# A change to a kernel

A Trainium2 kernel in raw Bass. Each change is traced through the code before it is run; then its result is given, and at the end why.

## The inputs

From the reference program:

~~~python
kernel_name = 'mk_xattn_seq_d1_seqx_r4_cb2d96'
~~~

The reference program's inputs, by name, type and shape:

~~~text
x: float32 [16, 512, 256]
ctx_1024: float32 [16, 1601, 256]
L0_xattn_Wq: float32 [256, 256]
L0_xattn_bq: float32 [256]
L0_xattn_Wk: float32 [256, 256]
L0_xattn_bk: float32 [256]
L0_xattn_Wv: float32 [256, 256]
L0_xattn_bv: float32 [256]
L0_xattn_Wo: float32 [256, 256]
L0_xattn_bo: float32 [256]
L0_xattn_W1: float32 [256, 1024]
L0_xattn_b1: float32 [1024]
L0_xattn_W2: float32 [1024, 256]
L0_xattn_b2: float32 [256]
L0_xattn_ln_q_g: float32 [256]
L0_xattn_ln_q_b: float32 [256]
L0_xattn_ln_ff_g: float32 [256]
L0_xattn_ln_ff_b: float32 [256]
~~~

## The kernel

This version passes the check below. Parts that the changes do not touch are left out, as marked.

~~~python
import itertools
from contextlib import ExitStack
import concourse.bass as bass
from concourse import mybir
F32 = mybir.dt.float32
BF16 = mybir.dt.bfloat16
I32 = mybir.dt.int32
ACT = mybir.ActivationFunctionType
ALU = mybir.AluOpType
AX = mybir.AxisListType
P = 128
B, LQ, D = 16, 512, 256
LK = 1601
H, DH = 16, 16
FF = 1024
EPS = 1e-5
KC = D // P
FM = FF // P
KT = (LK + P - 1) // P
LAST = LK - (KT - 1) * P
CHUNK = 512
NCH = (LK + CHUNK - 1) // CHUNK
QT = LQ // P
HH = H // 2
UNITS = KT * 2
BLOCK = 32
RUN = BLOCK * KC
BLOCKS = (LK + BLOCK - 1) // BLOCK
PROBS = 3
PARTS = 3
K_ROWS = (0, 0, 0, 1, 1, 2)
Q_ROWS = (0, 1, 2, 0, 1, 0)
STACK = 16 * len(K_ROWS)
ROWS = STACK + PARTS
VH = DH + 1
VW = VH * HH
# ... lines 37 to 44 stand in the diff
    return P if t < KT - 1 else LAST
def width(c):
    return min(CHUNK, LK - c * CHUNK)
def tiles_in(c):
    return range(4 * c, min(4 * c + 4, KT))
FINISHING = ("wo", "h", "w1", "w2")
BOTH = (
    [("v", (1, 0)), ("v", (1, 1)), ("wo", 0), ("v", (1, 2)), ("v", (1, 3)), ("h", 0), ("wo", 1), ("w1", (0, 0)),
     ("w1", (0, 1)), ("turn", 0), ("w1", (0, 2))],
    [("w1", (0, 3))] + [("k", (0, c)) for c in range(4)]
    + [("x", 0), ("x", 1), ("q", 0), ("turn", 0), ("w2", (0, 0))],
    [("w2", (0, 1)), ("v", (0, 0)), ("h", 1), ("v", (0, 1)), ("w1", (1, 0)), ("v", (0, 2)), ("w1", (1, 1)),
     ("v", (0, 3)), ("k", (1, 0)), ("turn", 0), ("k", (1, 1))],
    [("k", (1, 2)), ("k", (1, 3)), ("w1", (1, 2)), ("q", 1), ("w1", (1, 3)), ("w2", (1, 0)), ("w2", (1, 1)),
# ... lines 59 to 85 left out
LAST_BATCH = (BOTH[0],) + tuple(kept(q, lambda kind: kind in FINISHING + ("turn",)) for q in (1, 2)) \
    + (kept(3, lambda kind: kind in FINISHING),)
PER_BATCH = sum(map(len, BOTH))
PROLOGUE = ([(0, "k", c) for c in range(NCH)] + [(0, "x", 0), (0, "x", 1), (0, "q", 0)] + [(0, "v", c) for c in range(NCH)]
            + [(1, "k", c) for c in range(NCH)] + [(1, "q", 0)])
OPENING_RING = 4
# ... lines 92 to 98 stand in the diff
LATE_RING = 3
def starts(first, quarters):
    return [first + sum(map(len, quarters[:q])) for q in range(4)]
def half_of(kind, arg):
    return arg if kind in ("k", "v") else (arg, 0) if kind == "q" else (None, arg)
def batch_of(b, kind, arg):
    return b - 1 if kind in FINISHING else b if kind == "v" and arg[0] == 1 else b + 1
def products(kind, arg):
    if kind == "v":
        return [(t, kc) for t in tiles_in(arg) for kc in range(KC)]
    first, second = {"turn": (QT, 1), "x": (QT, 1), "k": (1, KC), "q": (1, KC), "wo": (2, 2), "h": (KC, 2), "w1": (2, KC), "w2": (1, FM)}[kind]
# ... lines 110 to 120 left out
TAIL = width(NCH - 1)
M_STEPS = [step for r in range(M_ROWS) for step in [(r, c) for c in range(NCH - 1)] + [(r, None)] * (r % 4 == 3)]
# ... lines 123 to 133 left out
def maxima(b, q, slot):
    ahead, m = (1, EARLY + slot) if slot < OWN else (2, slot - OWN)
    if isinstance(b, int) and b == B - 1 and q + ahead >= 4:
# ... lines 137 to 160 left out
def xattn_kernel(nc, x, ctx, wq, bq, wk, bk, wv, bv, wo, bo, w1, b1, w2, b2, gq, cq, gf, cf, out):
    with ExitStack() as stack:
# ... lines 163 to 173 left out
        bq_c = sb("bq_c", [P, KC])
        bk_c = sb("bk_c", [P, KC])
# ... lines 176 to 178 left out
        gq_c, cq_c, gf_c, cf_c = (sb(n, [P, KC]) for n in ("gq_c", "cq_c", "gf_c", "cf_c"))
# ... lines 180 to 188 left out
        q_parts = sb("q_parts", [P, PARTS, LQ], BF16)
        k_stack = [sb(f"k_stack{s}", [ROWS, HH, LK], BF16) for s in range(2)]
        q_stack = [sb(f"q_stack{s}", [ROWS, HH, LQ], BF16) for s in range(2)]
# ... lines 192 to 198 left out
        o_sb = sb("o_sb", [P, LQ])
        denom = sb("denom", [P, LQ])
        inverse = sb("inverse", [P, LQ // 32, 3])
        attT = sb("attT", [P, 2, LQ])
        stats = sb("stats", [P, QT, 6])
        moments = sb("moments", [P, QT, 2])
        rstd, half_var, newton = (sb(n, [P, QT]) for n in ("rstd", "half_var", "newton"))
        resid = [sb(f"resid{i}", [P, 2, D]) for i in range(2)]
# ... lines 207 to 211 left out
        o_ps = stack.enter_context(nc.psum_tensor("o_ps", [P, LQ], F32))
        side = stack.enter_context(nc.psum_tensor("side", [P, CHUNK], F32))
        rows_ps = stack.enter_context(nc.psum_tensor("rows_ps", [P, 2, CHUNK], F32))
# ... lines 215 to 221 left out
        hT_of, ffT_of, h_of = [hT, late_hT], [ffT, late_ff], [h_nat, late_h]
# ... lines 223 to 239 left out
        loaded_first = sem("loaded_first")
        loaded_second = sem("loaded_second")
        loaded_output = sem("loaded_output")
        opened = [sem(f"opened_{n}") for n in ("k", "q")]
# ... lines 244 to 249 left out
        ones_set = sem("ones_set")
        beside_set = sem("beside_set")
        stack_ones = sem("stack_ones")
# ... lines 253 to 257 left out
        h_guessed = sem("h_guessed")
# ... lines 259 to 266 left out
        split = sem("split")
# ... lines 268 to 274 left out
        inverted = sem("inverted")
        att_ready = sem("att_ready")
# ... lines 277 to 282 left out
        h_ready = sem("h_ready")
# ... lines 284 to 295 left out
        def per_quarter(n, b, q, more):
            return b * (4 * n) + (n * q + more)
        def probs_of(b, q, t):
            return per_quarter(KT, b, q, t) % PROBS
        def walk(eng, prologue, quarter, epilogue, tallies=()):
            prologue()
            for q, c in enumerate(starts(BEFORE, FIRST)):
                quarter(0, q, (0, c), FIRST[q])
            for b in range(1, B - 1):
                for q, c in enumerate(starts(LATER, BOTH)):
                    quarter(b, q, (b, c), BOTH[q])
            for q, c in enumerate(starts(LATER, LAST_BATCH)):
                quarter(B - 1, q, (B - 1, c), LAST_BATCH[q])
# ... lines 309 to 318 stand in the diff
            heads = slice(4 * (g % 2), 4 * (g % 2) + 4)
            for slot, part in enumerate(rows):
                first = rows.index(part)
                if slot != first:
                    queue.dma_start(dst[16 * slot:16 * slot + 16, heads, :],
                                    dst[16 * first:16 * first + 16, heads, :]).then_inc(stack_landed[g], 16)
        def column(queue, dst, src, n, landed):
            with nc.allow_non_contiguous_dma(reason="a bias, once"):
                queue.dma_start(dst[:, 0:n], src.rearrange("(c p) -> p c", p=P)).then_inc(landed, 16)
        def load_rows(queue, dst, src, landed):
            for kc in range(KC):
                for p in range(P // BLOCK):
                    first = RUN * p + BLOCK * kc
                    queue.dma_start(dst[BLOCK * p:BLOCK * (p + 1), kc, :], src[first:first + BLOCK, :])\
                        .then_inc(landed, 16)
        block = stack.enter_context(nc.Block())
        @block.sync
        def _(sp):
            def load_ctx(b, c):
                dst, landed, _ = ctx_place(b, c)
                if b == 0 and c == NCH - 1:
                    sp.wait_ge(beside_set, 1)
                elif b > 0:
                    sp.wait_ge(ctx_turned, (b * NCH + c - 1) * KC)
                first, blocks = CHUNK * c, min(CHUNK // BLOCK, (LK - CHUNK * c) // BLOCK)
                left = LK - first - BLOCK * blocks if c == NCH - 1 else 0
                for p in range(P // BLOCK):
                    part, channels = slice(BLOCK * p, BLOCK * (p + 1)), slice(RUN * p, RUN * (p + 1))
                    sp.dma_start(dst[part, 0:RUN * blocks].rearrange("r (j i) -> r j i", i=RUN),
                                 ctx[b, first:first + BLOCK * blocks, channels].rearrange("(j r) i -> r j i", r=BLOCK))\
                        .then_inc(landed, 16)
                    if left:
                        sp.dma_start(dst[BLOCK * p:BLOCK * p + left, RUN * blocks:RUN * (blocks + 1)],
                                     ctx[b, LK - left:LK, channels]).then_inc(landed, 16)
            def load_x(b):
                sp.dma_start(x_nat[:, :, :], x[b].rearrange("(t p) d -> p t d", p=P)).then_inc(x_landed, 16)
            def load_resid(b, hf):
                wait_apart(sp, y_stored[hf], b * 16)
                sp.dma_start(resid[hf][:, :, :], x[b, QH * hf:QH * (hf + 1), :].rearrange("(t p) d -> p t d", p=P))\
                    .then_inc(resid_landed[hf], 16)
            def repeat(b, g):
                wait_apart(sp, placed[g], placed_by(b, g))
                for dst, rows in ((k_stack[g // 2], K_ROWS), (q_stack[g // 2], Q_ROWS)):
                    repeat_parts(sp, dst, rows, g)
            def fill_stacks(b, s):
                wait_apart(sp, scores_ready, per_quarter(UNITS, b, 2 * s - 2, 0))
                wait_apart(sp, split, b * 10 + (5 * s + 4))
                place(sp, k_stack[s], k_parts, K_ROWS, 2 * s)
                wait_apart(sp, split, b * 10 + (5 * s + 5))
                place(sp, q_stack[s], q_parts, Q_ROWS, 2 * s)
                place(sp, k_stack[s], k_parts, K_ROWS, 2 * s + 1)
                repeat(b, 2 * s)
                place(sp, q_stack[s], q_parts, Q_ROWS, 2 * s + 1)
                repeat(b, 2 * s + 1)
            def place_shift(q, start, k):
                wait_apart(sp, side_read, step_value(start, k))
                g = q % 2
                for i in range(PARTS):
                    sp.dma_start(q_stack[q // 2][STACK + i:STACK + i + 1, 4 * g:4 * g + 4, :],
                                 shift_parts[4 * i:4 * i + 4, :])\
                        .then_inc(shift_landed, 16)
            def store_y(b, hf, start, k):
                if start is None:
                    sp.wait_ge(late_added, k)
                else:
                    sp.wait_ge(side_read, step_value(start, k))
                sp.dma_start(out[b, QH * hf:QH * (hf + 1), :].rearrange("(t p) d -> p t d", p=P), resid[hf][:, :, :])\
                    .then_inc(y_stored[hf], 16)
            def prologue():
                load_ctx(0, 0)
                load_x(0)
                for c in range(1, NCH):
                    load_ctx(0, c)
# ... lines 392 to 397 stand in the diff
                    sp.dma_start(dst[:, :], src.partition_broadcast(P)).then_inc(loaded_output, 16)
                for e in range(2):
                    for j in range(4):
                        first = 32 * j + 16 * e
                        rows = wo.rearrange("(g e j d) n -> e j d g n", g=2, e=2, j=4)[e, j]
                        sp.dma_start(wo_sb[first:first + 16, :, :], rows).then_inc(loaded_output, 16)
                        with nc.allow_non_contiguous_dma(reason="a bias, once"):
                            sp.dma_start(bv_col[first:first + 16, :],
# ... lines 406 to 412 stand in the diff
                    sp.dma_start(dst[:, :, :], src.rearrange("(c p) n -> p c n", p=P)).then_inc(loaded, 16)
                for dst, src, n in ((b1_c, b1, FM), (gf_c, gf, KC), (cf_c, cf, KC)):
                    column(sp, dst, src, n, loaded)
                place_shift(0, (0, BEFORE - 1), 0)
                load_ctx(1, 0)
                load_ctx(1, 1)
            def quarter(b, q, start, steps):
                last = isinstance(b, int) and b == B - 1
# ... lines 421 to 425 left out
                if q == 1 and not last:
# ... lines 427 to 429 left out
                if q == 2:
                    if not last:
# ... lines 432 to 434 left out
                if q == 3 and b < B - 2:
# ... lines 436 to 443 left out
            def epilogue(start):
                load_resid(B - 1, 1)
                for hf in range(2):
                    store_y(B - 1, hf, None, LATE_DVE.index(("w2", (hf, 1))) + 1)
                for hf in range(2):
                    sp.wait_ge(y_stored[hf], 16 * B)
            walk(sp, prologue, quarter, epilogue)
        @block.gpsimd
        def _(pool):
            seq = Tally(pool_seq)
            def read_parts(b, s, use):
                n, w = 5 * s + use, width(use) if use < NCH else LQ
                parts, off = (k_parts, CHUNK * use) if use < NCH else (q_parts, 0)
                src, first, second = whole[:, n % 2, 0:w], parts[:, 0, off:off + w], parts[:, 1, off:off + w]
                pool.wait_ge(first_parts, b * 10 + n + 1)
                wait(pool, split, b * 10 + n)
                seq.inc(nc.gpsimd.tensor_tensor(rest[:, 0:w], src, first, ALU.subtract))
                seq.inc(nc.gpsimd.tensor_tensor(second, src, first, ALU.subtract))
                pool.wait_ge(pool_seq, seq.value)
                nc.gpsimd.tensor_tensor(parts[:, 2, off:off + w], rest[:, 0:w], second, ALU.subtract).then_inc(split, 1)
# ... lines 464 to 466 left out
            def normalise(src, dst, tiles, ready, first=0):
                y, v, t = (m[:, first:first + tiles] for m in (rstd, half_var, newton))
                for _ in range(3):
                    follow(nc.gpsimd.tensor_tensor(t, y, y, ALU.mult))
                    follow(nc.gpsimd.tensor_tensor(t, t, v, ALU.mult))
                    follow(nc.gpsimd.tensor_scalar(t, t, 1.5, None, ALU.add))
                    follow(nc.gpsimd.tensor_tensor(y, y, t, ALU.mult))
                for n in range(tiles):
                    last = nc.gpsimd.tensor_scalar(dst[:, n, :], src[:, n, :], moments[:, first + n, 0:1],
                                                   rstd[:, first + n:first + n + 1],
                                                   ALU.subtract, ALU.mult)
                last.then_inc(ready, 1)
# ... lines 479 to 481 left out
            def normalise_sum(b, hf, late=0):
                pool.wait_ge(h_guessed, b * 2 + (hf + 1))
                normalise(resid[hf], h_of[late], 2, h_ready, 2 * late)
            def add_output_bias(b, hf):
                pool.wait_ge(resid_landed[hf], b * 16 + 16)
                nc.gpsimd.tensor_tensor(resid[hf][:, :, :], resid[hf][:, :, :],
                                        bo_row[:, :].unsqueeze(1).broadcast_to((P, 2, D)),
                                        ALU.add).then_inc(resid_ready, 1)
            def add_mlp_bias(b, hf):
                pool.wait_ge(h_ready, b * 2 + (hf + 1))
                nc.gpsimd.tensor_tensor(resid[hf][:, :, :], resid[hf][:, :, :],
                                        b2_row[:, :].unsqueeze(1).broadcast_to((P, 2, D)),
                                        ALU.add).then_inc(mlp_biased, 1)
            def scale_group(b, q):
                pool.wait_ge(inverted, per_quarter(1, b, q, 1))
                if q % 2 == 0:
                    nc.gpsimd.tensor_tensor(attT[:, q // 2, :], o_sb[:, :], denom[:, :], ALU.mult).then_inc(att_ready, 1)
                else:
                    follow(nc.gpsimd.tensor_tensor(o_sb[:, :], o_sb[:, :], denom[:, :], ALU.mult))
                    nc.gpsimd.tensor_tensor(attT[:, q // 2, :], attT[:, q // 2, :], o_sb[:, :], ALU.add)\
                        .then_inc(att_ready, 1)
            def splits(b, steps):
                for kind, arg in steps:
                    if kind in ("k", "q"):
                        s, c = half_of(kind, arg)
                        read_parts(b, s, c if kind == "k" else NCH)
            def prologue():
                pool.memset(ident[:, :], 0.0).then_inc(ident_made, 1)
                pool.wait_ge(ident_made, 1)
                pool.affine_select(out=ident[:, :], in_=ident[:, :], compare_op=ALU.not_equal, fill=1.0, base=0,
                                   pattern=[[-1, P]], channel_multiplier=1).then_inc(ident_made, 1)
                pool.wait_ge(ident_made, 2)
# ... lines 514 to 525 stand in the diff
                pool.wait_ge(bo_made, 1)
                pool.wait_ge(loaded_output, 16 * N_OUTPUT)
            def quarter(b, q, start, steps):
                kinds = steps
                if q == 3:
                    splits(b + 1, steps)
                if q > 0:
                    scale_group(b, q - 1)
                elif not (isinstance(b, int) and b == 0):
                    scale_group(b - 1, 3)
                if ("wo", 0) in kinds:
                    for hf in range(2):
                        add_output_bias(b - 1, hf)
                    for hf in range(2):
                        normalise_sum(b - 1, hf)
                        add_mlp_bias(b - 1, hf)
                if ("x", 0) in kinds:
                    normalise_x(b + 1)
                if q != 3:
                    splits(b + 1, steps)
# ... lines 546 to 554 stand in the diff
        def _(act):
            def halves_step(src, kind, arg, ff, tanh, h):
                if kind == "h":
                    for kc in range(KC):
                        last = nc.scalar.activation(h[:, kc, :], src[:, QH * kc:QH * (kc + 1)], ACT.Identity,
                                                    bias=cf_c[:, kc:kc + 1], scale=gf_c[:, kc:kc + 1])
                    return last
                for half in range(2):
                    m = 2 * arg[1] + half
                    cols = slice(QH * half, QH * (half + 1))
                    nc.scalar.activation(ff[:, m, :], src[:, cols], ACT.Identity, bias=half_b1[:, m:m + 1], scale=0.5)
                    last = nc.scalar.activation(tanh[:, cols], src[:, cols], ACT.Tanh, bias=half_b1[:, m:m + 1], scale=0.5)
                return last
            def late_step(n, kind, arg):
                act.wait_ge(late_ready, LATE.index((kind, arg)) + 1)
                hf = arg if kind == "h" else arg[0]
                turn = 0 if kind == "h" else (4 * arg[0] + arg[1])
                if turn > 1:
                    act.wait_ge(silu_done, (B - 1) * 8 + turn - 1)
                halves_step(late_bank((kind, arg)), kind, arg, ffT_of[hf], late_tanh if turn % 2 else tanh_sb, hT_of[hf])\
                    .then_inc(late_read, 1)
            def side_step(b, s, start, k, kind, arg, bank=None):
                src = side if bank is None else bank
                if kind in ("wo", "w2"):
                    return
                act.wait_ge(side_ready, step_value(start, k))
                if kind == "turn":
                    last = nc.scalar.copy(shift_parts[:, :], src[0:4 * PARTS, :])
                elif kind == "x":
                    last = nc.scalar.activation(qnT[:, arg, :], src[:, :], ACT.Identity, bias=cq_c[:, arg:arg + 1],
                                                scale=gq_c[:, arg:arg + 1])
                elif kind == "h":
                    last = halves_step(src, kind, arg, ffT, tanh_sb, hT)
                elif kind == "v":
                    if arg == 0:
                        wait(act, pv_done, per_quarter(KT, b, 2 * s - 2, 0))
                    tiles, rows = tiles_in(arg), keys_in(tiles_in(arg)[-1])
                    dst = v_sb[s][0:rows, tiles[0]:tiles[-1] + 1, 0:VH * HH].rearrange("p t (h e) -> p t h e", e=VH)
                    last = nc.scalar.copy(dst[:, :, :, 0:DH], src[0:rows, 0:P * len(tiles)].rearrange(
                        "p (t h e) -> p t h e", t=len(tiles), e=DH))
                elif kind in ("k", "q"):
                    use = arg if kind == "k" else NCH
                    n, w = 5 * s + use, width(use) if use < NCH else LQ
                    parts, off = (k_parts, CHUNK * use) if kind == "k" else (q_parts, 0)
                    bias, scale = (bk_c[:, s:s + 1], 1.0) if kind == "k" else (bq_c[:, s:s + 1], 1.0 / DH ** 0.5)
                    if kind == "k" and arg == 0:
                        if s == 1 and isinstance(b, int) and b == 0:
                            act.wait_ge(opened[0], 16 * PLACED // 2)
                        for g in (2 - 2 * s, 3 - 2 * s):
                            wait(act, placed[g], placed_by(b + s - 1, g))
                    wait(act, split, b * 10 + (n - 1))
                    nc.scalar.activation(whole[:, n % 2, 0:w], src[:, 0:w], ACT.Identity, bias=bias, scale=scale)\
# ... lines 607 to 610 left out
                else:
                    hf, m2 = arg
                    for half in range(2):
                        m = 2 * m2 + half
                        last = nc.scalar.activation(ffT[:, m, :], src[:, QH * half:QH * (half + 1)], ACT.Identity,
                                                    bias=half_b1[:, m:m + 1], scale=0.5)
                    last.then_inc(side_read, 1)
# ... lines 618 to 623 left out
                last.then_inc(side_read, 1)
            def copy_group(b, q):
                act.wait_ge(pv_done, per_quarter(KT, b, q, KT))
                wait(act, att_ready, per_quarter(1, b, q, 0))
                nc.scalar.copy(o_sb[:, :], o_ps[:, :]).then_inc(o_copied, 1)
            def exponentials(b, q, u):
                t, pair = u // 2, u % 2
                rows = keys_in(t)
                act.wait_ge(scores_ready, per_quarter(UNITS, b, q, u + 1))
                if pair == 0:
                    wait(act, pv_done, per_quarter(KT, b, q, t + 1 - PROBS))
                nc.scalar.activation(probs[0:rows, probs_of(b, q, t), 2 * LQ * pair:2 * LQ * (pair + 1)],
# ... lines 636 to 644 stand in the diff
                        act.wait_ge(loaded_first, 16 * N_FIRST)
                        nc.scalar.mul(bq_c[:, :], bq_c[:, :], 1.0 / DH ** 0.5).then_inc(setup_done, 1)
                        act.wait_ge(setup_done, 1)
                    if (s, kind, arg) == (0, "v", 0):
                        act.wait_ge(ones_set, 1)
# ... lines 650 to 656 stand in the diff
                side_step(0, 0, (0, n), 0, "turn", 0)
                act.wait_ge(loaded, 16 * N_LOADS)
                nc.scalar.mul(half_b1[:, :], b1_c[:, :], 0.5).then_inc(setup_done, 1)
                act.wait_ge(setup_done, 2)
            def quarter(b, q, start, steps):
                unit, reads = iter(range(UNITS)), iter(chosen(q, steps, ("v", "k", "q", "x", "turn", "h", "w1")))
# ... lines 663 to 676 left out
            def epilogue(start):
                copy_group(B - 1, 3)
# ... lines 679 to 682 left out
        def _(dve):
            seq = Tally(dve_seq)
            def link(ins):
                seq.inc(ins)
                dve.wait_ge(dve_seq, seq.value)
            def take_moments(src, tiles, stage, guessed, free, first=0):
                y, v = (m[:, first:first + tiles] for m in (rstd, half_var))
                if stage == 0:
                    for n in range(tiles):
                        seq.inc(nc.vector.bn_stats(stats[:, first + n, :], src[:, n, :]))
                elif stage == 1:
# ... lines 694 to 696 left out
                    for n in range(tiles):
                        seq.inc(nc.vector.bn_aggr(moments[:, first + n, :], stats[:, first + n, :]))
                else:
                    dve.wait_ge(dve_seq, seq.value)
                    link(nc.vector.tensor_scalar(v, moments[:, first:first + tiles, 1], EPS, None, ALU.add))
                    link(nc.vector.tensor_scalar(y.bitcast(I32), v.bitcast(I32), -0.5, float(0x5F3759DF),
                                                 ALU.mult, ALU.add))
                    nc.vector.tensor_scalar(v, v, -0.5, None, ALU.mult).then_inc(guessed, 1)
            def add_sum(kind, arg, sums):
                if kind == "wo":
                    dst, sums = resid[arg][:, :, :], sums[:, :].rearrange("p (t d) -> p t d", d=D)
                else:
                    dst, sums = resid[arg[0]][:, arg[1], :], sums[:, 0:D]
                return nc.vector.tensor_tensor(dst, sums, dst, ALU.add)
            def add_step(b, start, k, kind, arg):
                hf = arg if kind == "wo" else arg[0]
                dve.wait_ge(side_ready, step_value(start, k))
                if kind == "wo":
# ... lines 715 to 718 left out
            def late_sum(kind, arg):
                hf = arg if kind == "wo" else arg[0]
                dve.wait_ge(late_ready, LATE.index((kind, arg)) + 1)
                if kind == "wo":
                    dve.wait_ge(resid_ready, (B - 1) * 2 + (hf + 1))
                else:
                    dve.wait_ge(mlp_biased, (B - 1) * 2 + (hf + 1))
                add_sum(kind, arg, late_bank((kind, arg))).then_inc(late_added, 1)
            def late_moments(hf):
                dve.wait_ge(late_added, LATE_DVE.index(("wo", hf)) + 1)
                for stage in range(STAGES):
                    take_moments(resid[hf], 2, stage, h_guessed, [] if hf else [(h_ready, (B - 1) * 2)], 2 * hf)
            def late_silu(hf, m2):
                dve.wait_ge(late_read, LATE_ACT.index(("w1", (hf, m2))) + 1)
                z = ffT_of[hf][:, 2 * m2:2 * m2 + 2, :]
                t = (late_tanh if m2 % 2 else tanh_sb[:, :]).rearrange("p (m q) -> p m q", q=QH)
                nc.vector.scalar_tensor_tensor(z, t, 1.0, z, ALU.add, ALU.mult).then_inc(silu_done, 1)
# ... lines 736 to 740 left out
            def finish_silu(b, arg):
# ... lines 742 to 744 left out
                nc.vector.scalar_tensor_tensor(z, tanh_sb[:, :], 1.0, z, ALU.add, ALU.mult).then_inc(silu_done, 1)
            def x_moments(b, stage):
                if stage == 0:
                    dve.wait_ge(x_landed, b * 16 + 16)
                free = [] if isinstance(b, int) and b == 0 else \
                    [(xn_ready, 1)] if isinstance(b, int) and b == 1 else [(h_ready, (b - 1) * 2)]
                take_moments(x_nat, QT, stage, x_guessed, free)
            def split_first(use):
                w, off = (width(use), CHUNK * use) if use < NCH else (LQ, 0)
                src = whole[:, use % 2, 0:w]
                parts = [(k_parts if use < NCH else q_parts)[:, part, off:off + w] for part in range(PARTS)]
                dve.wait_ge(first_parts, use + 1)
                wait(dve, split, use)
                seq.inc(nc.vector.tensor_tensor(rest[:, 0:w], src, parts[0], ALU.subtract))
                seq.inc(nc.vector.tensor_tensor(parts[1], src, parts[0], ALU.subtract))
                dve.wait_ge(dve_seq, seq.value)
                nc.vector.tensor_tensor(parts[2], rest[:, 0:w], parts[1], ALU.subtract).then_inc(split, 1)
            def turn_ctx(b, n, values_made):
                c, kc = divmod(n, KC)
                place, landed, loads = ctx_place(b, c)
                w = BLOCK * ((width(c) + BLOCK - 1) // BLOCK)
                if kc == 0:
                    dve.wait_ge(landed, loads)
                if n == 0 and b > 0:
                    dve.wait_ge(side_ready, values_made)
                nc.vector.transpose(ctxT[:, kc, CHUNK * c:CHUNK * c + w].rearrange("p (j r) -> p j r", r=BLOCK),
                                    place[:, 0:KC * w].rearrange("p (j k i) -> p j k i", k=KC, i=BLOCK)[:, :, kc, :])\
                    .then_inc(ctx_turned, 1)
            def invert_denominators(b, q, stage):
                blocks = denom[:, :].rearrange("p (c r) -> p c r", r=32)
                if stage == 0:
                    dve.wait_ge(o_copied, per_quarter(1, b, q, 1))
                    seq.inc(nc.vector.transpose(denom[:, :], o_sb[:, :]))
                else:
                    dve.wait_ge(dve_seq, seq.value)
                    link(nc.vector.reciprocal(inverse[:, :, 1], blocks[:, :, DH - q % 2]))
                    first = 1 - q % 2
                    nc.vector.transpose(denom[:, :].rearrange("p (c e r) -> p c e r", e=2, r=DH),
                                        inverse[:, :, first:first + 2].unsqueeze(3).broadcast_to((P, LQ // 32, 2, DH)))\
                        .then_inc(inverted, 1)
            def read_rows(b, q, m):
                r, c = M_STEPS[m]
                dve.wait_ge(rows_ready, per_quarter(len(M_STEPS), b, q, m + 1))
                if c is None:
                    dst = chunk_max[:, r - 3:r + 1, NCH - 1]
                    src = rows_ps[:, m % 2, 0:4 * TAIL].rearrange("p (r k) -> p r k", k=TAIL)
                else:
                    dst, src = chunk_max[:, r, c:c + 1], rows_ps[:, m % 2, :]
                nc.vector.tensor_reduce(dst, src, AX.X, ALU.max).then_inc(rows_read, 1)
            def negate_maxima(b, q):
                dve.wait_ge(rows_read, per_quarter(len(M_STEPS), b, q, len(M_STEPS)))
                link(nc.vector.tensor_reduce(neg_max[:, :, :], chunk_max[:, :, :].rearrange("p (t h) c -> p t h c", h=4),
                                             AX.X, ALU.max))
                link(nc.vector.tensor_scalar(neg_max[:, :, :], neg_max[:, :, :], -1.0, None, ALU.mult))
                for part in range(PARTS - 1):
                    link(nc.vector.tensor_copy(neg_parts[:, :, part, :], neg_max[:, :, :]))
                    link(nc.vector.tensor_tensor(neg_max[:, :, :], neg_max[:, :, :], neg_parts[:, :, part, :],
                                                 ALU.subtract))
                nc.vector.tensor_copy(neg_parts[:, :, PARTS - 1, :], neg_max[:, :, :]).then_inc(max_negated, 1)
            def prologue():
                nc.vector.memset(inverse[:, :, :], 0.0)
                nc.vector.memset(neg_parts[:, :, :, :], 0.0)
                for n in range(KC):
# ... lines 808 to 818 stand in the diff
                for m in range(len(M_STEPS)):
                    read_rows(0, 0, m)
                    if m == SPREAD_AT:
                        dve.wait_ge(loaded_output, 16 * N_OUTPUT)
                        dve.wait_ge(bv_spread, 1)
                        for g in range(2):
                            nc.vector.tensor_scalar(probs[:, 0, P * g:P * (g + 1)], ones, bv_col[:, g:g + 1], None,
                                                    ALU.mult).then_inc(bv_spread, 1)
                negate_maxima(0, 0)
                dve.wait_ge(bo_product, 1)
                nc.vector.tensor_tensor(bo_row[:, :], o_ps[:, 0:D], bo_row[:, :], ALU.add).then_inc(bo_made, 1)
            def quarter(b, q, start, steps):
                bm, qm = (b, q + 1) if q < 3 else (b + 1, 0)
                row, stage, x_stage, turn = itertools.count(), iter(range(2)), iter(range(STAGES)), itertools.count()
                silus, sums, adds = (iter(chosen(q, steps, (kind,))) for kind in ("w1", "wo", "w2"))
                moment = itertools.product(chosen(q, steps, ("wo",)), range(STAGES))
                for what in VECTOR[q]:
# ... lines 836 to 845 left out
                    elif what == "n":
                        if bm < B:
                            negate_maxima(bm, qm)
                    elif what == "x":
                        if b < B - 1:
                            x_moments(b + 1, next(x_stage))
                    elif what == "t":
                        if b < B - 1:
                            before = FIRST[0] if b == 0 else BOTH[0]
                            turn_ctx(b + 1, next(turn), step_value(start, before.index(("v", (1, NCH - 1))) - len(before)))
# ... lines 856 to 859 left out
                    elif what == "b":
                        step, n = next(moment)
                        if step:
                            sum_moments(b - 1, start, step[0], step[2], n)
                    else:
# ... lines 865 to 876 stand in the diff
                for kind, arg in LATE_DVE[2:]:
                    late_sum(kind, arg)
            walk(dve, prologue, quarter, epilogue, [(seq, DVE_SEQ_PER_BATCH)])
        @block.tensor
        def _(pe):
            side_bank = side
            def side_product(b, s, start, k, kind, arg, product, n, last, late=False, opening=None):
                i, j = product
                side = late_bank((kind, arg)) if late else side_bank if opening is None else opening_bank(opening)
                hf = 0 if not late else arg[0] if kind in ("w1", "w2") else arg
                if n == 0:
# ... lines 888 to 893 left out
                    elif (kind, arg) in LATE_ACT:
                        wait(pe, late_read, LATE_ACT.index((kind, arg)) + 1 - LATE_RING)
                        if kind == "w1":
                            pe.wait_ge(late_read, LATE_ACT.index(("h", hf)) + 1)
                    if kind == "k" and s == 0:
                        pe.wait_ge(ctx_turned, b * (NCH * KC) + (arg + 1) * KC)
# ... lines 900 to 903 left out
                    elif kind == "wo":
                        pe.wait_ge(att_ready, b * 4 + 4)
                    elif kind == "h":
                        pe.wait_ge(h_ready, b * 2 + (arg + 1))
# ... lines 908 to 915 left out
                elif kind == "k":
                    ins = nc.tensor.matmul(side[:, 0:width(arg)], wk_sb[:, j, P * s:P * (s + 1)],
                                           ctxT[:, j, CHUNK * arg:CHUNK * arg + width(arg)],
                                           start=(j == 0), stop=(j == KC - 1))
                elif kind == "q":
                    ins = nc.tensor.matmul(side[:, :], wq_sb[:, j, P * s:P * (s + 1)], qnT[:, j, :],
                                           start=(j == 0), stop=(j == KC - 1))
                elif kind == "v":
                    rows, t = keys_in(i), i - 4 * arg
                    ins = nc.tensor.matmul(side[0:rows, P * t:P * (t + 1)], ctxT[:, j, P * i:P * i + rows],
                                           wv_sb[:, j, P * s:P * (s + 1)], start=(j == 0), stop=(j == KC - 1))
                elif kind == "wo":
                    q0 = QH * arg + P * i
                    ins = nc.tensor.matmul(side[:, D * i:D * (i + 1)], attT[:, j, q0:q0 + P], wo_sb[:, j, :],
                                           start=(j == 0), stop=(j == 1))
                elif kind == "h":
                    ins = nc.tensor.transpose(side[:, QH * i + P * j:QH * i + P * (j + 1)], h_of[hf][:, j, P * i:P * (i + 1)],
                                              ident[:, :])
                elif kind == "w1":
                    m = 2 * arg[1] + i
                    ins = nc.tensor.matmul(side[:, QH * i:QH * (i + 1)], w1_sb[:, j, P * m:P * (m + 1)], hT_of[hf][:, j, :],
                                           start=(j == 0), stop=(j == KC - 1))
# ... lines 938 to 941 left out
                if last:
# ... lines 943 to 954 left out
            def make_rows(b, q, m):
                r, c = M_STEPS[m]
                s = q // 2
                if m == 0:
                    if isinstance(b, int) and b == q == 0:
                        for landed in opened:
                            pe.wait_ge(landed, 16 * PLACED // 2)
# ... lines 962 to 964 left out
                wait(pe, rows_read, per_quarter(len(M_STEPS), b, q, m - 1))
                for row in [r] if c is not None else range(r - 3, r + 1):
                    t, h = row // 4, 4 * (q % 2) + row % 4
                    k0, w, d0 = (CHUNK * c, CHUNK, 0) if c is not None else (CHUNK * (NCH - 1), TAIL, TAIL * (row - r + 3))
                    last = nc.tensor.matmul(rows_ps[:, m % 2, d0:d0 + w], q_stack[s][0:STACK, h, P * t:P * (t + 1)],
                                            k_stack[s][0:STACK, h, k0:k0 + w], start=True, stop=True)
                last.then_inc(rows_ready, 1)
            def make_scores(b, q, u, n):
                t, s = u // 2, q // 2
                if n == 0:
                    if u == 0:
                        pe.wait_ge(shift_landed, per_quarter(16 * PARTS, b, q, 16 * PARTS))
                    wait(pe, exp_done, per_quarter(UNITS, b, q, u - 1))
                j = 2 * (u % 2) + n
                h = 4 * (q % 2) + j
                ins = nc.tensor.matmul(scores[0:keys_in(t), LQ * j:LQ * (j + 1)],
                                       k_stack[s][:, h, P * t:P * t + keys_in(t)], q_stack[s][:, h, :],
# ... lines 982 to 984 left out
            def multiply_v(b, q, t):
                pe.wait_ge(exp_done, per_quarter(UNITS, b, q, 2 * t + 2))
                if t == 0:
                    wait(pe, o_copied, per_quarter(1, b, q, 0))
                    if isinstance(b, int) and b == q == 0:
                        pe.wait_ge(bo_made, 1)
                rows = keys_in(t)
                for j in range(4):
                    col = VH * (4 * (q % 2) + j) - DH * (q % 2)
                    last = nc.tensor.matmul(o_ps[32 * j:32 * j + 32, :], v_sb[q // 2][0:rows, t, col:col + 32],
                                            probs[0:rows, probs_of(b, q, t), LQ * j:LQ * (j + 1)],
                                            start=(t == 0), stop=(t == KT - 1))
                last.then_inc(pv_done, 1)
            def prologue():
                pe.wait_ge(ident_made, 3)
                m, beside = 0, len(PROLOGUE) - BESIDE_MAXIMA
# ... lines 1001 to 1007 stand in the diff
                        for g in range(2):
                            last = nc.tensor.matmul(o_ps[:, 0:D], probs[:, 0, P * g:P * (g + 1)], wo_sb[:, g, :],
                                                    start=(g == 0), stop=(g == 1))
                        last.then_inc(bo_product, 1)
                    if n >= beside:
                        while m < FIRST_MAXIMA + 5 * (n - beside):
                            make_rows(0, 0, m)
                            m += 1
                        m += 2
                    opening_step(s, n, kind, arg)
# ... lines 1018 to 1024 stand in the diff
                bm, qm = (b, q + 1) if q < 3 else (b + 1, 0)
                score, row, tile, side = iter(range(2 * UNITS)), itertools.count(), iter(range(-1, KT - 1)), \
                    iter(side_products(q, steps))
                for what in TENSOR[q]:
                    if what == "s":
# ... lines 1030 to 1034 left out
                    elif what == "d":
                        todo = next(side)
                        if todo:
                            k, kind, which, product, n, last = todo
                            s, c = half_of(kind, which)
                            b_of = per_quarter(1, bm, qm, 1) if kind == "turn" else batch_of(b, kind, which)
                            side_product(b_of, s, start, k, kind, c, product, n, last)
# ... lines 1042 to 1049 left out
            def epilogue(start):
                multiply_v(B - 1, 3, KT - 1)
                pe.wait_ge(rows_read, B * 4 * len(M_STEPS))
                pe.wait_ge(side_read, step_value(start, -1))
                for kind, arg in LATE:
                    todo = products(kind, arg)
                    for n, product in enumerate(todo):
                        side_product(B - 1, None, None, None, kind, arg, product, n, n == len(todo) - 1, late=True)
            walk(pe, prologue, quarter, epilogue)
_W = "L0_xattn_"
_INS = ["x", "ctx_1024", _W + "Wq", _W + "bq", _W + "Wk", _W + "bk", _W + "Wv", _W + "bv", _W + "Wo", _W + "bo",
        _W + "W1", _W + "b1", _W + "W2", _W + "b2", _W + "ln_q_g", _W + "ln_q_b", _W + "ln_ff_g", _W + "ln_ff_b"]
def kernel(**inputs):
# ... lines 1063 to 1071 left out
    args.append(nc.dram_tensor("out", (B, LQ, D), F32, kind="ExternalOutput").ap())
    xattn_kernel(nc, *args)
    return run_bass_kernel_spmd(nc, [arrays], core_ids=[0]).results[0]["out"]
~~~

## The check

Each version is built for the chip and then run in the instruction-level simulator with its race detector on. The run must end, and the outputs must be finite and agree with the reference within bounds. A version can fail by a data race, a semaphore race, a deadlock, NaN or inf, wrong values, a read of memory that it has not written, or a refusal by the build. The simulator fills memory that was never written with NaN and refuses most reads of bytes that still belong to an earlier tile.

## Change 1, to the kernel above

~~~diff
--- before.py
+++ after.py
@@ -37,8 +37,8 @@
 QH = LQ // 2
 PLACED = 2 * 4 * PARTS
 REPEATED = 2 * (len(K_ROWS) - PARTS)
-N_FIRST = 4 + KC * (P // 32)
-N_SECOND = 1 + KC * (P // 32)
+N_FIRST = 2 + KC * (P // 32)
+N_SECOND = 3 + KC * (P // 32)
 N_OUTPUT = 2 + 16
 N_LOADS = 2 + 3
 def keys_in(t):
@@ -92,7 +92,7 @@
 BESIDE_MAXIMA = NCH + 1
 BEFORE = len(PROLOGUE) + 1
 LATER = BEFORE + sum(map(len, FIRST)) - PER_BATCH
-LATE = ([("wo", 0), ("wo", 1), ("h", 0)] + [("w1", (0, m)) for m in range(4)] + [("h", 1)]
+LATE = ([("wo", 0), ("wo", 1), ("h", 0)] + [("w1", (0, m)) for m in range(3)] + [("h", 1), ("w1", (0, 3))]
         + [("w1", (1, m)) for m in range(4)] + [("w2", (hf, i)) for hf in range(2) for i in range(2)])
 LATE_ACT = [step for step in LATE if step[0] in ("h", "w1")]
 LATE_DVE = [step for step in LATE if step[0] in ("wo", "w2")]
@@ -309,10 +309,10 @@
             epilogue((B - 1, LATER + sum(map(len, LAST_BATCH))))
         def placed_by(b, g):
             return (b + (g > 0)) * (16 * PLACED)
-        def place(queue, dst, src, rows, g, landed=None):
+        def place(queue, dst, src, rows, g, landed=None, heads=range(4)):
             for part in range(PARTS):
                 slot = rows.index(part)
-                for h in range(4 * (g % 2), 4 * (g % 2) + 4):
+                for h in (4 * (g % 2) + j for j in heads):
                     queue.dma_start(dst[16 * slot:16 * slot + 16, h, :], src[16 * h:16 * h + 16, part, :])\
                         .then_inc(placed[g] if landed is None else landed, 16)
         def repeat_parts(queue, dst, rows, g):
@@ -392,6 +392,8 @@
                 load_rows(sp, wv_sb, wv, loaded_second)
                 sp.wait_ge(split, NCH)
                 place(sp, k_stack[0], k_parts, K_ROWS, 0, opened[0])
+                sp.wait_ge(split, NCH + 1)
+                place(sp, q_stack[0], q_parts, Q_ROWS, 0, opened[1], range(2, 4))
                 sp.wait_ge(opened[0], 16 * PLACED // 2)
                 repeat_parts(sp, k_stack[0], K_ROWS, 0)
                 for dst, src in ((bo_row, bo), (b2_row, b2)):
@@ -406,7 +408,6 @@
                                          bv.rearrange("(g e j d) -> e j d g", g=2, e=2, j=4)[e, j])\
                                 .then_inc(loaded_output, 16)
                 place(sp, k_stack[0], k_parts, K_ROWS, 1)
-                sp.wait_ge(split, NCH + 1)
                 place(sp, q_stack[0], q_parts, Q_ROWS, 1)
                 repeat(0, 1)
                 for dst, src in ((w1_sb, w1), (w2_sb, w2)):
@@ -514,12 +515,14 @@
                 pool.tensor_copy(ident_bf[:, :], ident[:, :]).then_inc(ident_made, 1)
                 pool.memset(v_sb[0][:, :, :], 1.0).then_inc(ones_set, 1)
                 pool.memset(ctx_place(0, NCH - 1)[0][:, 2 * RUN:3 * RUN], 0.0).then_inc(beside_set, 1)
+                pool.memset(k_stack[0][STACK:ROWS, :, 0:LK // 2], 1.0).then_inc(stack_ones, 1)
+                pool.wait_ge(stack_ones, 1)
                 normalise_x(0)
                 pool.memset(v_sb[1][:, :, :], 1.0).then_inc(ones_set, 1)
                 pool.wait_ge(ones_set, 2)
                 for s in range(2):
-                    pool.memset(k_stack[s][STACK:ROWS, :, :], 1.0).then_inc(stack_ones, 1)
-                    pool.wait_ge(stack_ones, s + 1)
+                    pool.memset(k_stack[s][STACK:ROWS, :, (0 if s else LK // 2):LK], 1.0).then_inc(stack_ones, 1)
+                    pool.wait_ge(stack_ones, s + 2)
                 for s, kind, arg in PROLOGUE:
                     if s == 1:
                         read_parts(0, s, arg if kind == "k" else NCH)
@@ -546,9 +549,7 @@
             def epilogue(start):
                 for hf in range(2):
                     add_output_bias(B - 1, hf)
-                scale_group(B - 1, 3)
                 for hf in range(2):
-                    normalise_sum(B - 1, hf, hf)
                     add_mlp_bias(B - 1, hf)
             walk(pool, prologue, quarter, epilogue, [(seq, POOL_SEQ_PER_BATCH)])
         @block.scalar
@@ -636,9 +637,11 @@
                                      scores[0:rows, 2 * LQ * pair:2 * LQ * (pair + 1)], ACT.Exp)\
                     .then_inc(exp_done, 1)
             def prologue():
+                for dst, src in ((bk_c, bk), (bq_c, bq)):
+                    column(act, dst, src, KC, loaded_first)
                 load_rows(act, wk_sb, wk, loaded_first)
-                for dst, src in ((bk_c, bk), (bq_c, bq), (gq_c, gq), (cq_c, cq)):
-                    column(act, dst, src, KC, loaded_first)
+                for dst, src in ((gq_c, gq), (cq_c, cq)):
+                    column(act, dst, src, KC, loaded_second)
                 act.dma_start(wq_sb[:, :, :], wq.rearrange("(c p) n -> p c n", p=P)).then_inc(loaded_second, 16)
                 for n, (s, kind, arg) in enumerate(PROLOGUE):
                     if (s, kind, arg) == (0, "k", 0):
@@ -650,7 +653,7 @@
                     side_step(0, s, (0, 0), n, kind, arg, opening_bank(n))
                     if (s, kind) == (0, "q"):
                         act.wait_ge(split, NCH + 1)
-                        place(act, q_stack[0], q_parts, Q_ROWS, 0, opened[1])
+                        place(act, q_stack[0], q_parts, Q_ROWS, 0, opened[1], range(0, 2))
                         act.wait_ge(opened[1], 16 * PLACED // 2)
                         repeat_parts(act, q_stack[0], Q_ROWS, 0)
                 n = len(PROLOGUE)
@@ -808,11 +811,12 @@
                     turn_ctx(0, n, None)
                 for stage in range(STAGES):
                     x_moments(0, stage)
-                for c in range(1, NCH):
-                    for n in range(KC):
-                        turn_ctx(0, KC * c + n, None)
-                    split_first(c - 1)
-                for use in (NCH - 1, NCH):
+                for n in range(KC, 3 * KC):
+                    turn_ctx(0, n, None)
+                split_first(0)
+                for n in range(3 * KC, NCH * KC):
+                    turn_ctx(0, n, None)
+                for use in range(1, NCH + 1):
                     split_first(use)
                 ones = denom[:, 0:P]
                 nc.vector.memset(ones, 1.0).then_inc(bv_spread, 1)
@@ -865,12 +869,30 @@
                         step = next(sums if what == "a" else adds)
                         if step:
                             add_step(b - 1, start, *step)
+            def late_scale():
+                dve.wait_ge(inverted, per_quarter(1, B - 1, 3, 1))
+                link(nc.vector.tensor_tensor(o_sb[:, :], o_sb[:, :], denom[:, :], ALU.mult))
+                nc.vector.tensor_tensor(attT[:, 1, :], attT[:, 1, :], o_sb[:, :], ALU.add).then_inc(att_ready, 1)
+            def late_normalise(hf):
+                y, v, t = (m[:, 2 * hf:2 * hf + 2] for m in (rstd, half_var, newton))
+                dve.wait_ge(h_guessed, (B - 1) * 2 + (hf + 1))
+                for _ in range(3):
+                    link(nc.vector.tensor_tensor(t, y, y, ALU.mult))
+                    link(nc.vector.tensor_tensor(t, t, v, ALU.mult))
+                    link(nc.vector.tensor_scalar(t, t, 1.5, None, ALU.add))
+                    link(nc.vector.tensor_tensor(y, y, t, ALU.mult))
+                for n in range(2):
+                    last = nc.vector.tensor_scalar(h_of[hf][:, n, :], resid[hf][:, n, :], moments[:, 2 * hf + n, 0:1],
+                                                   rstd[:, 2 * hf + n:2 * hf + n + 1], ALU.subtract, ALU.mult)
+                last.then_inc(h_ready, 1)
             def epilogue(start):
                 for stage in range(2):
                     invert_denominators(B - 1, 3, stage)
+                late_scale()
                 for hf in range(2):
                     late_sum("wo", hf)
                     late_moments(hf)
+                    late_normalise(hf)
                 for kind, arg in LATE_ACT:
                     if kind == "w1":
                         late_silu(*arg)
@@ -1001,7 +1023,7 @@
                 for n, (s, kind, arg) in enumerate(PROLOGUE):
                     if (s, kind, arg) == (0, "k", 0):
                         pe.wait_ge(loaded_first, 16 * N_FIRST)
-                    if (s, kind, arg) == (0, "q", 0):
+                    if (s, kind, arg) == (0, "x", 0):
                         pe.wait_ge(loaded_second, 16 * N_SECOND)
                     if n == beside + 3:
                         pe.wait_ge(bv_spread, 3)
@@ -1018,7 +1040,7 @@
                 for m in range(m, len(M_STEPS)):
                     make_rows(0, 0, m)
                 side_step(1, None, (0, BEFORE - 1), 0, "turn", 0)
-                pe.wait_ge(stack_ones, 2)
+                pe.wait_ge(stack_ones, 3)
                 pe.wait_ge(ones_set, 2)
                 pe.wait_ge(loaded, 16 * N_LOADS)
             def quarter(b, q, start, steps):
~~~

### Trace

1. Hunks in order.
- a. `N_FIRST` becomes 2 + 2·4 = 10 and `N_SECOND` becomes 3 + 8 = 11; 16 times these are the wait values on `loaded_first` and `loaded_second`.
- b. `LATE`: `("h", 1)` moves ahead of `("w1", (0, 3))`; this touches the late banks, `late_read` and `late_ready` indices.
- c. `place` gains `heads`.
- d. The sp prologue places heads 2, 3 of `q_stack[0]` on `opened[1]` after `split >= NCH + 1`.
- e. The later sp wait on `split` is removed.
- f. Pool: the `k_stack[0]` ones memset is cut in two at `LK // 2`; `stack_ones` gets 3 increments.
- g. Pool epilogue loses `scale_group` and `normalise_sum`.
- h. Act prologue: `gq_c`, `cq_c` now count on `loaded_second`.
- i. Act places only heads 0, 1 of `q_stack[0]`.
- j. DVE prologue: order of `turn_ctx` and `split_first`.
- k. DVE gains `late_scale` and `late_normalise`: `o_sb`, `denom`, `attT`, `rstd`, `newton`, `h_of`, `att_ready`, `h_ready`.
- l. PE waits on `loaded_second` at `(0, "x", 0)` instead of `(0, "q", 0)`.
- m. PE waits `stack_ones >= 3`.

2. Load counts (a, h, l). `loaded_first`: two columns plus `load_rows` of `wk`, KC · 4 = 8 DMAs, total 10. `loaded_second`: 8 for `wv` on sp, `gq`, `cq`, `wq` on act, total 11. Both waits ask for the full count, so no partial sum can meet them. Does ScalarE read `gq_c` and `cq_c` before they land? The read is in `side_step` kind "x", after `act.wait_ge(side_ready, ...)`. PE raises `side_ready` for step `(0, "x", 0)` only after `pe.wait_ge(loaded_second, 16 * N_SECOND)`. That chain orders the read. `wq_sb` is read at `(0, "q", 0)`, later in PE's stream than the same wait.

3. The split placement (c, d, e, i). PLACED = 2·4·3 = 24, so the wait value is 16·24 // 2 = 192, twelve DMAs. Act issues 3 parts × 2 heads = 6 and sp issues 6; the sum is 12, and 192 is the final value. Heads 0, 1 and 2, 3 are disjoint. Act's `repeat_parts` reads heads 0 to 3 after `opened[1] >= 192`, which covers sp's six. sp waits `split >= 5` before reading `q_parts`; that same wait stands earlier in sp's stream than the g = 1 placement, so hunk e loses nothing. Can `split >= 5` depend on anything sp issues later? It needs the q product, which needs `loaded_second`, `x` and `ctx`, all issued before. ScalarE's wait on `opened[0]` for `(1, "k", 0)` is met by DMAs issued ahead of the new wait. No cycle forms.

4. Ones rows (f, m). Columns 0:800 first, then s = 0 writes 800:1601 and s = 1 writes 0:1601. Each increment is followed by its wait: 1, 2, 3. Partitions 96 to 98 are not touched by `place`, which writes rows 0 to 95. PE's wait for 3 precedes `make_scores`, the first reader of those rows.

5. DVE order (j). Turns are issued n = 0, 1, then 2 to 5, then `split_first(0)`, then 6, 7, then splits 1 to 4. `ctx_turned` still counts in n order. `split_first(0)` needs k chunk 0, hence `ctx_turned >= 2`, already issued. ScalarE's chunk 2 waits `split >= 1`, chunk 3 `split >= 2`; `split_first(1)` needs from other engines only `first_parts >= 2`. Turn 6 needs `beside_set`, raised by Pool before the new memset. `ctx_place` is left out; turns 2 to 5 carry their own `landed` waits. The order runs through.

6. New `LATE` (b). `LATE_ACT` is h0, w1(0,0), w1(0,1), w1(0,2), h1, w1(0,3), w1(1,0..3). PE's ring wait is index + 1 − 3: h1 waits `late_read >= 2`, w1(0,3) `>= 3`. `late_bank` is left out. For w1(1,·) PE waits `late_read >= 5`, the h1 read. h1 needs `h_ready >= 32`, which DVE gives before any `late_silu`. ScalarE's w1(0,2), turn 2, waits `silu_done >= 121`, which needs `late_silu(0,0)`; that follows `late_normalise(1)`, which needs only wo 1, early in `LATE`. No cycle here either.

7. `late_scale` (g, k). It waits `inverted >= 64`, raised by the transpose just before it, so `denom` and `o_sb` are ordered. It then reads and writes `attT[:, 1, :]`. Who wrote those bytes? Pool's `scale_group(15, 2)`, in quarter 3, raising `att_ready` to 63. DVE has no wait on `att_ready`. The indirect chain: `copy_group(15, 3)` has `wait(act, att_ready, per_quarter(1, b, q, 0))` = 63, then raises `o_copied` to 64, which `invert_denominators` stage 0 waits on. That orders Pool's write and also orders the new increment 63 → 64. PE's "wo" waits `att_ready >= 64`.

8. `late_normalise`, first half. It waits `h_guessed >= 31`; that increment sits on the last DVE op writing `v`, while `y` and `moments` were covered by `link` and the `dve_seq` wait. Every Newton op is linked, so the final `tensor_scalar` reads a finished `rstd`. `rstd[:, 0:2]` was last used by Pool's `normalise_sum(14, 1)`; `late_moments(0)` carries free `(h_ready, 30)`, applied in left-out lines. `newton[:, 0:2]` and `h_nat` writes follow that point. PE's earlier transposes of `h_nat` are covered by the epilogue `side_read` wait, then `late_ready`, which `late_sum` waits on. All operands are SBUF, fp32 scalars of one dtype, start partition 0.

9. `resid` against Pool. `add_mlp_bias(15, hf)` waits `h_ready >= 30 + hf + 1` and then overwrites `resid[hf]`. The increment is on the n = 1 op only; the n = 0 op reads `resid[hf][:, 0, :]` and writes `h_of[hf][:, 0, :]`. The Trainium skill, page "PSUM — Partial Sum Buffer", states that the VectorE queue is strict FIFO and that an engine-attached update fires on completion, so the last op's increment covers the earlier one. For hf = 1 the increment to 32 comes after `late_sum("wo", 1)` and linked ops; is it ordered with Pool's and PE's wait for 31? Past 30, only DVE increments, in order, so 31 can be met by one increment alone. `resid[1]` is read after `late_added` was waited on in `late_moments`. `late_sum` for w2 waits `mlp_biased`, which Pool still raises to 31 and 32.

10. Removed Pool waits: `inverted` and `h_guessed`. Pool's remaining ops touch `resid[hf]`, guarded by `resid_landed` and `h_ready`. Columns 2:4 of `rstd`, `half_var`, `newton` were last used by Pool's `normalise_x(15)`, which precedes its `normalise_sum(14, ·)` increments and `resid_ready >= 32`, waited on in `late_sum("wo", 1)`. The extra `link` calls fall in the epilogue, so the per-batch tally is unchanged.

11. Weighing. No printed line gives a fault. The riskiest new access is DVE's update of `attT[:, 1, :]`, closed by `wait(act, att_ready, ...)` in `copy_group` through `o_copied`; next is ScalarE's read of `gq_c`, closed by PE's moved wait. `late_bank` is unseen and remains the open risk. The forecast is a pass.

Verdict before the run: it passes the check (chance of passing: 77 in 100).

### Result

The version failed with a data race.

~~~text
RaceCondition: Serialization hazard (Pool instruction with Q7 core 6 writing SBUF partitions 96-111 then Pool instruction with Q7 core 0 writing SBUF partitions 96-111): the earlier instruction is Pool instruction #10 and engine Pool is only synchronized with Pool instructions through #7 when the current instruction issues; two Q7 cores both reading, or both writing, the same 16 SBUF partitions at the same time can corrupt data and hang the Pool engine (seen on trn2 hardware). Make the Pool engine wait for the earlier instruction's completion before it issues the current one.
Earlier instruction:
I-2943 :  PL Memset out=[dt.float32@ffT_set+1152:[[2048, 128], [1, 64]]] mode=Const constant=0  update:S[beside_set]++1
Current instruction:
I-2944 :  PL Memset out=[dt.bfloat16@k_stack0_set+1229568:[[12808, 3], [1601, 8], [1, 800]]] mode=Const constant=16256  update:S[stack_ones]++1
~~~

## Trying a fix

The message names two Pool writes. The earlier, #10, is the `beside_set` memset over 128 partitions, where core 6 writes 96-111. The current one is the new memset of `k_stack[0][STACK:ROWS, :, 0:LK // 2]`: `STACK` = 16·6 = 96 and `ROWS` = 99, and cores are counted from the operand's start partition, so core 0 writes there. Pool's last wait, `ident_made` at 2, covers instructions only through #7. The change hoisted the ones memset directly behind #10; before, `normalise_x(0)` and the wait for `ones_set` at 2 stood between. Different bytes do not help, because the hazard is over the 16 partitions. A repair has to make Pool wait for #10's completion before the new memset. A wait for `beside_set` at 1 does that and keeps the early first half. The second half follows the wait for `ones_set` at 2, and the `s = 1` memset and the first memset's successor follow waits on `stack_ones`, so no other printed place has the slip.

~~~diff
--- before.py
+++ after.py
@@ -516,4 +516,5 @@
                 pool.memset(v_sb[0][:, :, :], 1.0).then_inc(ones_set, 1)
                 pool.memset(ctx_place(0, NCH - 1)[0][:, 2 * RUN:3 * RUN], 0.0).then_inc(beside_set, 1)
+                pool.wait_ge(beside_set, 1)
                 pool.memset(k_stack[0][STACK:ROWS, :, 0:LK // 2], 1.0).then_inc(stack_ones, 1)
                 pool.wait_ge(stack_ones, 1)
~~~

The `beside_set` memset needs nothing from another engine, so the new wait ends and adds no cycle. It brings Pool's knowledge of its own work through #10, past the named instruction. No count or allocation changes, and sp's wait on `beside_set` stands as before. The remaining risk is a fault this early stop hid, most likely in the reordered `LATE` steps, whose `late_bank` is unseen, or in the DVE epilogue; the traced waits there hold, so a pass is more likely. Chance of passing: 82 in 100.

The patched version passed the check.

The run confirms that the wait for `beside_set` at 1 ends the hazard, and it shows no second fault; the patched version was not run on a chip. The patch cures the fault: I-2944 now issues only once I-2943 is complete. It gives up only the overlap of the cores between the new memset and the Pool instructions before it, and all that the change set out to do stays. The printed code shows no other place to mend.

## Why change 1 failed

The rule comes from the message: two Q7 cores must not both read, or both write, the same 16 partitions from two Pool instructions without a wait between them. In the passing kernel `pool.wait_ge(ones_set, 2)` stood directly before these memsets. The Trainium skill, page "GPSIMD Engine Reference", agrees that consecutive Pool instructions are no barrier between cores. On trn2 such a meeting has been seen to corrupt data and hang the engine; whether the cores meet depends on timing.

The trace in hindsight. Step 4 stopped short at "Each increment is followed by its wait: 1, 2, 3.", which is true. It checked the wait after the new memset, the bytes and the reader, but never the Pool instructions in front. The memsets starting at partition 96 had been fenced on both sides, while the new copy got only the second fence.

Step 5's "raised by Pool before the new memset" holds for the order of Pool's stream, which is all its deadlock argument needs; nothing there makes I-2943 complete before I-2944 issues. Step 4 also credits `place` with rows 0 to 95; it writes three slots and `repeat_parts` the others. Step 9 drew completion order from the FIFO queue; the cited page's words on completing in program order are about MATMULs. The counts in steps 2, 3, 6 and 7 recount correctly. Step 11's "No printed line gives a fault" is false: the added memset and the unfenced `beside_set` memset in front of it are both printed in the diff. The trace named no fault. The patched version passed with the new `LATE` order in place, so the open risk that step 11 saw in `late_bank` did not show in the check.

To carry over. When a Pool instruction is added or moved, compare the start partitions of its operands with those of the Pool instructions before and after it. Where the starts differ, so that two different cores would both read, or both write, the same 16 partitions, a wait for the earlier one's completion or an explicit drain must stand between the two, even when the bytes are disjoint. Compare with the waits that fenced it at its old place.
